# A change to a kernel

A Trainium2 kernel in Tile. Each change is traced through the code before it is run; then its result is given, and at the end why.

## The reference

~~~python
import numpy as np
import jax
import jax.numpy as jnp
def _softmax(x, axis=-1):
    return jax.nn.softmax(x, axis=axis)
def _gelu(x):
    return jax.nn.gelu(x, approximate=True)
def _silu(x):
    return jax.nn.silu(x)
def _sigmoid(x):
    return jax.nn.sigmoid(x)
def _layernorm(x, axis=-1, eps=1e-05):
    m = jnp.mean(x, axis=axis, keepdims=True)
    v = jnp.var(x, axis=axis, keepdims=True)
    return (x - m) / jnp.sqrt(v + eps)
def _scatter_add(tgt, idx, src, axis=0):
    return tgt.at[idx].add(src)
def _segment_sum(src, seg, n):
    return jax.ops.segment_sum(src, seg, n)
kernel_name = 'mk_macaron_d1_jaxref_r4_e671de'
def setup_inputs(seed: int=0):
    np.random.seed(seed)
    _w = jnp.asarray
    def _L0_attn_setup():
        import jax, jax.numpy as jnp
        import numpy as np
        EMB, HEADS = (256, 16)
        S = EMB // HEADS
        key = jax.random.key(seed)
        ks = jax.random.split(key, 7)
        b, t = (2, 512)
        sc = 0.02
        return {'x': jax.random.normal(ks[0], (b, t, EMB), jnp.float32), 'W_down': jax.random.normal(ks[1], (EMB, EMB), jnp.float32) * sc, 'tokeys': jax.random.normal(ks[2], (HEADS, S, S), jnp.float32) * sc, 'toqueries': jax.random.normal(ks[3], (HEADS, S, S), jnp.float32) * sc, 'tovalues': jax.random.normal(ks[4], (HEADS, S, S), jnp.float32) * sc, 'W_unify': jax.random.normal(ks[5], (EMB, EMB), jnp.float32) * sc, 'b_unify': jax.random.normal(ks[6], (EMB,), jnp.float32) * sc}
    _L0_attn_in = _L0_attn_setup()
    def _L0_ffn_setup():
        import jax, jax.numpy as jnp
        import numpy as np
        E = 8
        C = 320
        D = 256
        H = 1024
        B, S = (4, 512)
        key = jax.random.key(seed)
        ks = jax.random.split(key, 12)
        sc = 0.02
        return {'input': jax.random.normal(ks[0], (B, S, D), jnp.float32), 'router_w': jax.random.normal(ks[1], (D, E), jnp.float32) * sc, 'router_b': jnp.zeros((E,), jnp.float32), 'w1': jax.random.normal(ks[2], (E, D, H), jnp.float32) * sc, 'b1': jnp.zeros((E, H), jnp.float32), 'w2': jax.random.normal(ks[3], (E, H, D), jnp.float32) * sc, 'b2': jnp.zeros((E, D), jnp.float32), 'ow1': jax.random.normal(ks[4], (D, H), jnp.float32) * sc, 'ob1': jnp.zeros((H,), jnp.float32), 'ow2': jax.random.normal(ks[5], (H, D), jnp.float32) * sc, 'ob2': jnp.zeros((D,), jnp.float32)}
    _L0_ffn_in = _L0_ffn_setup()
    _d = {'L0_attn_x': _L0_attn_in['x'], 'L0_attn_W_down': _L0_attn_in['W_down'], 'L0_attn_tokeys': _L0_attn_in['tokeys'], 'L0_attn_toqueries': _L0_attn_in['toqueries'], 'L0_attn_tovalues': _L0_attn_in['tovalues'], 'L0_attn_W_unify': _L0_attn_in['W_unify'], 'L0_attn_b_unify': _L0_attn_in['b_unify'], 'L0_ffn_router_w': _L0_ffn_in['router_w'], 'L0_ffn_router_b': _L0_ffn_in['router_b'], 'L0_ffn_w1': _L0_ffn_in['w1'], 'L0_ffn_b1': _L0_ffn_in['b1'], 'L0_ffn_w2': _L0_ffn_in['w2'], 'L0_ffn_b2': _L0_ffn_in['b2'], 'L0_ffn_ow1': _L0_ffn_in['ow1'], 'L0_ffn_ob1': _L0_ffn_in['ob1'], 'L0_ffn_ow2': _L0_ffn_in['ow2'], 'L0_ffn_ob2': _L0_ffn_in['ob2']}
    _x0 = _d['L0_attn_x']
    _d['L0_attn_x'] = jax.random.normal(jax.random.fold_in(jax.random.key(seed), 1), (8, 1024, 256), dtype=_x0.dtype)
    del _x0
    return _d
def reference(L0_attn_x, L0_attn_W_down, L0_attn_tokeys, L0_attn_toqueries, L0_attn_tovalues, L0_attn_W_unify, L0_attn_b_unify, L0_ffn_router_w, L0_ffn_router_b, L0_ffn_w1, L0_ffn_b1, L0_ffn_w2, L0_ffn_b2, L0_ffn_ow1, L0_ffn_ob1, L0_ffn_ow2, L0_ffn_ob2):
    def _L0_attn_ref(x, W_down, tokeys, toqueries, tovalues, W_unify, b_unify):
        import jax, jax.numpy as jnp
        import numpy as np
        EMB, HEADS = (256, 16)
        S = EMB // HEADS
        b, t, e = x.shape
        h, s = (HEADS, S)
        scale = s ** (-0.25)
        xd = (x @ W_down).reshape(b, t, h, s)
        keys = jnp.einsum('bthk,hik->bthi', xd, tokeys) * scale
        queries = jnp.einsum('bthk,hik->bthi', xd, toqueries) * scale
        values = jnp.einsum('bthk,hik->bthi', xd, tovalues)
        dot = jnp.einsum('bqhs,bkhs->bhqk', queries, keys)
        attn = jax.nn.softmax(dot, axis=-1)
        out = jnp.einsum('bhqk,bkhs->bqhs', attn, values).reshape(b, t, e)
        return out @ W_unify + b_unify
    def _L0_ffn_ref(input, router_w, router_b, w1, b1, w2, b2, ow1, ob1, ow2, ob2):
        import jax, jax.numpy as jnp
        import numpy as np
        E = 8
        C = 320
        D = 256
        H = 1024
        B, S = (4, 512)
        Bq, Sq, Dq = input.shape
        N = Bq * Sq
        xf = input.reshape(N, Dq)
        probs = jax.nn.softmax(xf @ router_w + router_b, axis=-1)
        eid = jnp.argmax(probs, axis=-1)
        onehot = jax.nn.one_hot(eid, E, dtype=xf.dtype)
        rank = (jnp.cumsum(onehot, axis=0)[jnp.arange(N), eid] - 1.0).astype(jnp.int32)
        valid = rank < C
        pos = jnp.where(valid, rank, 0)
        vmask = valid.astype(xf.dtype)[:, None]
        buf = jnp.zeros((E, C, Dq), xf.dtype).at[eid, pos].add(xf * vmask)
        h = jax.nn.relu(jnp.einsum('ecd,edh->ech', buf, w1) + b1[:, None, :])
        y = jnp.einsum('ech,ehd->ecd', h, w2) + b2[:, None, :]
        y_tok = y[eid, pos] * vmask
        yov = jax.nn.relu(xf @ ow1 + ob1) @ ow2 + ob2
        out = y_tok + yov * (1.0 - vmask)
        return out.reshape(Bq, Sq, Dq)
    x = L0_attn_x
    x = x + 0.5 * _L0_ffn_ref(_layernorm(x, axis=-1), L0_ffn_router_w, L0_ffn_router_b, L0_ffn_w1, L0_ffn_b1, L0_ffn_w2, L0_ffn_b2, L0_ffn_ow1, L0_ffn_ob1, L0_ffn_ow2, L0_ffn_ob2)
    x = x + _L0_attn_ref(_layernorm(x, axis=-1), L0_attn_W_down, L0_attn_tokeys, L0_attn_toqueries, L0_attn_tovalues, L0_attn_W_unify, L0_attn_b_unify)
    x = x + 0.5 * _L0_ffn_ref(_layernorm(x, axis=-1), L0_ffn_router_w, L0_ffn_router_b, L0_ffn_w1, L0_ffn_b1, L0_ffn_w2, L0_ffn_b2, L0_ffn_ow1, L0_ffn_ob1, L0_ffn_ow2, L0_ffn_ob2)
    return x
_drawn_inputs = setup_inputs
def setup_inputs(seed=0):
    import zlib
    import numpy as np
    out = dict(_drawn_inputs(seed))
    spreads = {'L0_ffn_router_b': (0.0, 0.1),
     'L0_ffn_b1': (0.0, 0.285),
     'L0_ffn_b2': (0.0, 0.1),
     'L0_ffn_ob1': (0.0, 0.1),
     'L0_ffn_ob2': (0.0, 0.1)}
    factors = {'L0_attn_W_down': 8.0,
     'L0_attn_tokeys': 8.0,
     'L0_attn_toqueries': 8.0,
     'L0_attn_tovalues': 8.0,
     'L0_attn_W_unify': 8.0,
     'L0_attn_b_unify': 7.205}
    for name, (base, spread) in spreads.items():
        noise = np.random.default_rng([zlib.crc32(name.encode()), seed]).standard_normal(out[name].shape)
        drawn = base * np.exp(spread * noise) if base else spread * noise
        out[name] = jnp.asarray(drawn.astype(out[name].dtype))
    for name, factor in factors.items():
        out[name] = (out[name] * factor).astype(out[name].dtype)
    return out
~~~

## The kernel

This version passes the check below. Parts that the changes do not touch are left out, as marked.

~~~python
# ... lines 1 to 5 stand in the diff
from concourse._compat import with_exitstack
from concourse.ap import dram_disjoint_views
from concourse.masks import make_identity
F32 = mybir.dt.float32
I32 = mybir.dt.int32
F32R = mybir.dt.float32r
AF = mybir.ActivationFunctionType
ALU = mybir.AluOpType
AX = mybir.AxisListType
P = 128
B, T, D = 8, 1024, 256
N = B * T
NT = N // P
TB = T // P
KC = D // P
E, CAP, H = 8, 320, 1024
MC = H // P
SLOTS = E * CAP
REST = N - CAP
SURE = N - SLOTS
ROWS = SLOTS + REST
WIDE = 512
TAIL = 448
HEADS, S = 16, 16
# ... lines 30 to 35 stand in the diff
    ctx: ExitStack, tc, x_in, w_down, bdq, bdk, bdv, wu, b_unify,
    router_w, router_b, w1, b1t, w2, b2, ow1, ob1t, ow2, ob2, out,
):
    nc = tc.nc
    PSUM, DRAM = bass.MemoryType.PSUM, bass.MemoryType.DRAM
# ... lines 41 to 54 stand in the diff
            yield
    xs = [const.tile([P, TB, D], F32, tag=f"x{b}", name=f"x{b}") for b in range(B)]
    def load_x(b, src=x_in):
        nc.sync.dma_start(out=xs[b], in_=src[b].rearrange("(t p) d -> p t d", p=P))
    for b in range(3):
        load_x(b)
    def xt(t):
        return xs[t // TB][:, t % TB, :]
    def load(name, src, shape, pool=const):
        t = pool.tile(shape, F32, tag=name, name=name)
        nc.scalar.dma_start(out=t, in_=src)
        return t
    rw_sb = load("rw", router_w.rearrange("(k p) e -> p k e", p=P), [P, KC, E])
    rb_sb = load("rb", router_b.partition_broadcast(P), [P, E])
    b1_sb = load("b1", b1t, [P, E * MC])
    ob1_sb = load("ob1", ob1t, [P, MC])
    ob2_sb = load("ob2", ob2.partition_broadcast(P), [P, D])
    nc.gpsimd.tensor_scalar(ob2_sb, ob2_sb, 0.5, None, ALU.mult)
    ident = const.tile([P, P], F32, tag="ident", name="ident")
# ... lines 74 to 77 left out
    with tc.tile_pool(name="setup", bufs=1) as once:
        before = once.tile([P, P], F32, tag="before", name="before")
# ... lines 80 to 85 left out
    first = const.tile([P, E], F32, tag="first", name="first")
# ... lines 87 to 91 left out
    bufs = [dram.tile([ROWS, W], F32, tag=f"buf{f}", name=f"buf{f}") for f in range(2)]
    after_first = dram.tile([N, D], F32, tag="after_first", name="after_first")
    ahead_of_last = dram.tile([N, D], F32, tag="ahead", name="ahead_of_last")
    def clear(f, zero):
        for at, end in ((0, SLOTS), (SLOTS + SURE, ROWS)):
            nc.sync.dma_start(
                out=bufs[f][at:end, :].rearrange("(p r) d -> p r d", r=20),
                in_=zero[: (end - at) // 20].unsqueeze(1).to_broadcast(
                    [(end - at) // 20, 20, W]
                ),
            )
    small = ctx.enter_context(tc.tile_pool(name="small", bufs=3))
    ARRAY, DVE, POOL = 0, 1, 2
# ... lines 105 to 135 left out
    def norm_stats(name, b, mean, rstd):
        for _ in norm_steps(name, b, mean, rstd):
            pass
    def normed(pool, tag, name, t, mean, rstd, on=None, numbered=False):
        xn = pool.tile([P, W if numbered else D], F32, tag=tag, name=name)
# ... lines 141 to 147 left out
    def transposed(pool, tag, name, rows):
        width = sum(n for _, n in rows)
        ps = big(f"pt_{name}").rearrange("p (k c) -> p k c", k=KC)
        at = 0
        for r, n in rows:
            for k in range(KC):
                nc.tensor.transpose(
                    ps[:, k, at : at + n], r[:n, k * P : (k + 1) * P], ident[:n, :n]
                )
            at += n
        to = pool.tile([P, KC, width], F32, tag=tag, name=name)
        nc.scalar.copy(to, ps[:, :, :width])
        return to
    class Sized:
        def __init__(self, pool, sizes, other):
            self.pool, self.sizes, self.other = pool, sizes, other
        def tile(self, shape, dtype, tag, name):
            if tag not in self.sizes:
# ... lines 166 to 173 stand in the diff
    sums = []
    for i in range(2):
        t = const.tile([P, 4 + TB, E], F32, tag=f"sums{i}", name=f"sums{i}")
        nc.gpsimd.memset(t, 0.0)
        sums.append(t)
    def sums_before(vec, whole, width):
        a, b = (t[:, :, :width] for t in sums)
        nc.vector.tensor_copy(a[:, 5:, :], whole[:, : TB - 1, :])
        for step in (1, 2, 4):
            vec.tensor_tensor(b[:, 4:, :], a[:, 4:, :], a[:, 4 - step : -step, :], ALU.add)
            a, b = b, a
        return a[:, 4:, :]
    class Layer:
        def __init__(self, f):
            self.f = f
            def kept(name, shape, dtype=F32):
                return const.tile(shape, dtype, tag=f"{name}{f}", name=f"{name}{f}")
            self.mean = kept("mean", [P, NT])
            self.rstd = kept("rstd", [P, NT])
            self.slot = kept("slot", [P, NT], I32)
            self.count = kept("count", [P, 1], I32)
            self.seen = kept("seen", [P, E], F32R)
            self.lost = kept("lost", [P, 1], F32R)
            nc.vector.memset(self.seen.bitcast(F32), 0.0)
            nc.vector.memset(self.lost.bitcast(F32), 0.0)
            self.views = dram_disjoint_views(bufs[f], NT)
            self.old = ahead_of_last if f else x_in.rearrange("b t d -> (b t) d")
            new = out.rearrange("b t d -> (b t) d") if f else after_first
            self.new = dram_disjoint_views(new, ROWS // P + E)
        def of(self, t):
            return self.mean[:, t : t + 1], self.rstd[:, t : t + 1]
        def places(self, b, logits, pool, bank, vec):
            f, r = self.f, f"{self.f}_{b}"
            def wide(name, dtype=F32):
                return pool.tile([P, TB, E], dtype, tag="wide", name=f"{name}{r}")
            def one(name, dtype=F32):
                return pool.tile([P, TB], dtype, tag="one", name=f"{name}{r}")
# ... lines 211 to 240 left out
            count = pool.tile([P, E], F32, tag="count", name=f"counted{r}")
# ... lines 242 to 267 left out
            count = pool.tile([P, 1], F32, tag="count", name=f"lost{r}")
            nc.vector.tensor_reduce(count, past.bitcast(F32), AX.X, ALU.add)
            vec.tensor_tensor(self.lost, self.lost.bitcast(F32), count, ALU.add)
            if b == B - 1:
                yield ARRAY
                ps = bank(f"count{f}")
                nc.tensor.matmul(
                    ps[:, :E], lhsT=ones_r, rhs=self.lost.to_broadcast([P, E]),
                    start=True, stop=True,
                )
                nc.vector.tensor_copy(self.count, ps[:, :1])
            yield POOL
        def at(self, t):
            return bass.IndirectOffsetOnAxis(ap=self.slot[:, t : t + 1], axis=0)
        def send(self, t, xn):
            nc.gpsimd.indirect_dma_start(
                out=self.views[t], out_offset=self.at(t), in_=xn, in_offset=None,
                bounds_check=ROWS - 1, oob_is_err=True,
# ... lines 286 to 292 stand in the diff
                for t in range(b * TB + 4 * q, b * TB + 4 * q + 4):
# ... lines 294 to 302 stand in the diff
                        nc.tensor.matmul(
                            pl[:, at : at + E],
                            lhsT=xnt[:, k, i * P : (i + 1) * P],
                            rhs=rw_sb[:, k, :],
                            start=(k == 0),
                            stop=(k == KC - 1),
                        )
            logits = pool.tile([P, TB, E], F32, tag="logits", name=f"logits{self.f}_{b}")
            nc.vector.tensor_tensor(
                logits,
                pl[:, : TB * E].rearrange("p (t e) -> p t e", e=E),
# ... lines 314 to 425 stand in the diff
                    nc.gpsimd.iota(
                        zero[:, D : D + 1].bitcast(I32), pattern=[[1, 1]], base=N,
                        channel_multiplier=1,
                    )
                    clear(0, zero)
# ... lines 431 to 474 stand in the diff
            for i in range(2):
# ... lines 476 to 501 stand in the diff
            [(kind, int(h)) for kind, h in order.split()] for order in (
                "s0 s1 m2 m3 s0 s1 m2 m3 s0 s1", "s2 s3 m0 m1 s2 s3 m0 m1 s2 s3"
            )
        ]
        ORDER_OF_LAST = [("s", h) for _ in range(3) for h in range(4)]
        def bank(name):
            return use.sc.tile([P, 512], F32, tag="sc", name=name)
        def bank_v(name):
            return use.pm.tile([P, 512], F32, tag="pm", name=name)
        vps, V = [], S + 1
        for i in range(2):
            vp = kept.tile([P, TB * HEADS * V + S], F32, tag=f"vp{i}", name=f"vp{i}")
            nc.gpsimd.memset(vp, 1.0)
# ... lines 515 to 536 stand in the diff
        ]
        mrows = [dram.tile([P, 32], F32, tag=f"mrows{i}", name=f"mrows{i}") for i in range(4)]
        qts, kts, halves, outs_t, outs = {}, {}, {}, {}, {}
        def rows_transposed(name, b, mean, rstd, used):
            def rows(q):
                return [
                    normed(
                        use.pool, "xn", f"{name}_{b}_{t}", b * TB + t, mean[:, t : t + 1],
                        rstd[:, t : t + 1], nc.gpsimd,
# ... lines 546 to 552 left out
                to = use.pool.tile([P, KC, 512], F32, tag="xnt", name=f"T{name}_{b}_{q}")
# ... lines 554 to 564 left out
        def prepare(b):
# ... lines 566 to 573 left out
            def project(q, xnt):
                cols = slice(q * 512, (q + 1) * 512)
                xd = use.pool.tile([P, KC, 512], F32, tag="xd", name=f"xd{b}_{q}")
# ... lines 577 to 595 left out
                for m in range(KC):
# ... lines 597 to 602 left out
                    whole = use.pool.tile([P, 512], F32, tag="whole", name=f"whole_{b}_{q}_{m}")
# ... lines 604 to 607 left out
                for t in range(4 * q, 4 * q + 4, 2):
                    ps = bank(f"pv_{b}_{t}")
                    for i in range(2):
                        at = (t % 4 + i) * P
                        for m in range(KC):
                            nc.tensor.matmul(
                                ps[:, i * D + m * P : i * D + (m + 1) * P],
                                lhsT=xd[:, m, at : at + P],
                                rhs=bdv_sb[:, m, :],
                                start=True,
                                stop=True,
                            )
                    nc.scalar.copy(
                        vps[b % 2][:, : TB * HEADS * V].rearrange(
                            "p (t h s) -> p t h s", h=HEADS, s=V
                        )[:, t : t + 2, :, :S],
                        ps.rearrange("p (t h s) -> p t h s", h=HEADS, s=S),
# ... lines 625 to 630 stand in the diff
                    yield POOL
# ... lines 632 to 639 stand in the diff
                )
            nc.sync.dma_start(out=qt.bitcast(F32), in_=qrows[b][rows].rearrange("r c t -> (r c) t"))
        def lowest(n, q):
            ts = slice(4 * q, 4 * q + 4)
            low = use.pool.tile([P, 4, 4], F32, tag="lowest", name=f"lowest_{n}_{q}")
            both = use.pool.tile([P, 4, 4, 2], F32, tag="lowboth", name=f"lowboth_{n}_{q}")
            high = both.bitcast(F32R)[:, :, :, 0]
            for to in (low, high):
                nc.vector.tensor_tensor(
                    to, halves[n][:, ts, 0, :], halves[n][:, ts, 1, :], ALU.min
                )
            nc.vector.tensor_tensor(both[:, :, :, 1], low, both[:, :, :, 0], ALU.subtract)
            def spread():
                turned = use.pool.tile([P, 32], F32, tag="lowturned", name=f"lowturned_{n}_{q}")
                nc.vector.transpose(out=turned, in_=both.rearrange("p t h i -> p (t h i)"))
                at = (2 * n + q) % 4
                nc.sync.dma_start(out=mrows[at], in_=turned)
                nc.sync.dma_start(
                    out=ms[at].bitcast(F32)[0 : P : S, :].rearrange("c (b j) -> c b j", j=32),
                    in_=mrows[at].rearrange("(b c) j -> c b j", b=16),
                )
            later.append(spread)
        def passes(n, m, u, order, todo):
# ... lines 663 to 693 left out
                    ex = use.pool.tile([P, 512], F32, tag="ex", name=f"ex_{n}_{u}_{h}")
# ... lines 695 to 709 left out
                avs[n, q] = use.av.tile([P, 512], F32, tag="av", name=f"av_{n}_{q}")
# ... lines 711 to 724 left out
            turned = use.pool.tile([P, 512], F32, tag="turned", name=f"turned_{n}_{q}")
            nc.vector.transpose(out=turned, in_=avs[n, q])
            by = turned.rearrange("p (j r) -> p j r", r=32)
            rec = use.pool.tile([P, 16], F32, tag="rec", name=f"rec_{n}_{q}")
# ... lines 729 to 742 left out
                o = outs[b, g // 2, q] = use.pool.tile([P, 512], F32, tag="ho", name=f"ho_{n}_{q}")
# ... lines 744 to 771 left out
            logits = use.pool.tile([P, TB, E], F32, tag="logits", name=f"logits1_{b}")
# ... lines 773 to 800 left out
        def stats(b):
            sl = slice(b * TB, (b + 1) * TB)
            yield from norm_steps(f"a{b}", b, amean[:, sl], arstd[:, sl])
        later = []
        def afterwards(n=0):
            for _ in range(len(later) - n):
                later.pop(0)()
        beside = []
        def due(kind):
            return min((w for w in beside if w[1] == kind), key=lambda w: w[0], default=None)
        def step(kind):
            work = due(kind)
            if work is None:
                return
            try:
                work[1] = next(work[2]) or ARRAY
            except StopIteration:
                beside.remove(work)
        def done_by(n):
            while any(by <= n for by, _, _ in beside):
                for kind in (POOL, DVE, ARRAY):
                    if any(by <= n and what == kind for by, what, _ in beside):
                        step(kind)
        def queue(n):
            b, g = divmod(n, G)
            if n + 2 < PAIRS:
                fetch(n + 2)
            if g == 0:
                if b > 0:
# ... lines 830 to 855 stand in the diff
                    weigh(*last, parts=parts)
            for n in range(PAIRS):
                ahead = n + 1 < PAIRS
                queue(n)
                for u in range(UNITS):
                    todo = {}
                    old = len(later)
                    slots = SLOTS_OF[n % G < 2]
                    if ahead:
                        passes(n, n + 1, u, ORDERS[0], todo)
                        other = u % TB in slots[0] and due(ARRAY) is not None
                        whole = other or u % TB < 2
# ... lines 868 to 873 left out
                    else:
                        passes(n, None, u, ORDER_OF_LAST, todo)
                        weighed()
                        other = False
# ... lines 878 to 883 left out
                    if not other:
                        step(POOL)
                    last = (n, u, [todo["ex", h] for h in range(4)])
                    afterwards(len(later) - old)
                    if ahead and u % TB == TB - 1:
                        lowest(n + 1, u // TB)
                if ahead:
                    done_by(n)
            weighed()
            afterwards()
# ... lines 894 to 947 stand in the diff
def kernel(**inputs):
    import numpy as _np
    import concourse.bacc as _bacc
    import concourse.tile as _tile
    from concourse import mybir as _mybir
    from concourse.bass_utils import run_bass_kernel_spmd as _run
    a = {k.split("_", 2)[2]: _np.ascontiguousarray(v) for k, v in inputs.items()}
    def blocks(w, groups, apart):
        to = _np.zeros((P, groups, P), w.dtype)
        per = HEADS // groups
        for h in range(HEADS):
            r, c = (h % 8) * S, (h % per) * apart
            to[r : r + S, h // per, c : c + S] = w[h].T
        return to
# ... lines 962 to 986 left out
    for name, v in arrays.items():
        feed[f"in_{name}_dram"] = v
        args.append(
            nc.dram_tensor(
# ... lines 991 to 993 left out
    for i, (shape, dtype) in enumerate(_OUTS):
        dt = _mybir.dt.from_np(_np.dtype(dtype))
        args.append(nc.dram_tensor(f"out_{i}_dram", shape, dt, kind="ExternalOutput").ap())
# ... lines 997 to 1001 left out
~~~

## The check

Each version is built for the chip and then run in the instruction-level simulator with its race detector on. The run must end, and the outputs must be finite and agree with the reference within bounds. A version can fail by a data race, a semaphore race, a deadlock, NaN or inf, wrong values, a read of memory that it has not written, or a refusal by the build. The simulator fills memory that was never written with NaN and refuses most reads of bytes that still belong to an earlier tile. Tile gives a tile its slot at its first write; tiles of one tag take their slots in the order in which the code first writes them, while other ready work may be reordered; a deadlock over slots is found when the kernel is built.

## Change 1, to the kernel above

~~~diff
--- before.py
+++ after.py
@@ -1,5 +1,5 @@
 from contextlib import ExitStack, contextmanager
-from itertools import islice
+from itertools import chain, islice
 import concourse.bass as bass
 import concourse.tile as tile
 from concourse import mybir
@@ -30,6 +30,7 @@
 G = HEADS // 4
 EPS = 1e-5
 W = D + 4
+BESIDE = 8
 AHEAD = 5
 @with_exitstack
 def macaron(
@@ -41,14 +42,15 @@
     const = ctx.enter_context(tc.tile_pool(name="const", bufs=1))
     dram = ctx.enter_context(tc.tile_pool(name="dram", bufs=1, space=DRAM))
     psum = {}
+    ordered = {mybir.EngineType.PE, mybir.EngineType.Activation, mybir.EngineType.DVE}
     def big(name):
         return psum["big"].tile([P, 1024], F32, tag="big", name=name)
     def acc(name):
         return psum["acc"].tile([P, 512], F32, tag="acc", name=name)
     @contextmanager
-    def two_sizes(name):
+    def two_sizes(name, bigs):
         with tc.tile_pool(
-            name=f"{name}_big", bufs=3, space=PSUM, reuse_waits="tile"
+            name=f"{name}_big", bufs=bigs, space=PSUM, reuse_waits="tile"
         ) as psum["big"], tc.tile_pool(
             name=f"{name}_acc", bufs=2, space=PSUM, reuse_waits="tile"
         ) as psum["acc"]:
@@ -166,8 +168,8 @@
                 return self.other.tile(shape, dtype, tag=tag, name=name)
             return self.pool.tile(shape, dtype, tag=tag, name=name, bufs=self.sizes[tag])
     @contextmanager
-    def space(name, sizes, other=None):
-        with tc.tile_pool(name=name, bufs=1, reuse_waits="tile") as pool:
+    def space(name, sizes, other=None, side=None):
+        with tc.tile_pool(name=name, bufs=1, side=side, reuse_waits="tile") as pool:
             yield Sized(pool, sizes, other)
     amean = const.tile([P, NT], F32, tag="amean", name="amean")
     arstd = const.tile([P, NT], F32, tag="arstd", name="arstd")
@@ -286,7 +288,7 @@
             )
         def route(self, pool, b):
             sl = slice(b * TB, (b + 1) * TB)
-            norm_stats(f"f{self.f}_{b}", b, self.mean[:, sl], self.rstd[:, sl])
+            yield from norm_steps(f"f{self.f}_{b}", b, self.mean[:, sl], self.rstd[:, sl])
             pl = acc(f"pl_{self.f}_{b}")
             rows = []
             for q in range(TB // 4):
@@ -294,9 +296,11 @@
                     rows.append(
                         normed(pool, "send", f"rn_{self.f}_{t}", t, *self.of(t), numbered=True)
                     )
+                yield
                 xnt = transposed(
                     pool, "xnt", f"rT_{self.f}_{b}_{q}", [(r, P) for r in rows[4 * q :]]
                 )
+                yield
                 for i in range(4):
                     at = (4 * q + i) * E
                     for k in range(KC):
@@ -314,112 +318,114 @@
                 rb_sb.unsqueeze(1).to_broadcast([P, TB, E]),
                 ALU.add,
             )
-            for _ in self.places(b, logits, pool, acc, nc.vector):
-                pass
+            yield from self.places(b, logits, pool, acc, nc.vector)
             for i, xn in enumerate(rows):
                 self.send(b * TB + i, xn)
-        def hidden(self, pool, tag, name, wa, xnt, width, bias):
-            hs = []
-            for m in range(0, MC, 2):
-                ps = big(f"ph_{name}_{m}")
-                for i in range(2):
-                    for k in range(KC):
-                        nc.tensor.matmul(
-                            ps[:, i * 512 : i * 512 + width],
-                            lhsT=wa[:, k, (m + i) * P : (m + i + 1) * P],
-                            rhs=xnt[:, k, :],
-                            start=(k == 0),
-                            stop=(k == KC - 1),
-                        )
-                h = pool.tile([P, 2, width], F32, tag=tag, name=f"h_{name}_{m}")
-                nc.scalar.activation(
-                    h[:, 0, :], ps[:, :width], AF.Relu, bias=bias[:, m : m + 1]
-                )
-                nc.vector.tensor_scalar(
-                    h[:, 1, :], ps[:, 512 : 512 + width], bias[:, m + 1 : m + 2], 0.0,
-                    ALU.add, ALU.max,
-                )
-                hs += [h[:, 0, :], h[:, 1, :]]
-            return hs
-        def load(self, pool, name, at, count):
-            rows = []
-            for c in range(0, count, P):
+        def load(self, pool, name, at, count, weights, bias, after):
+            rows, olds = [], []
+            ids = pool.tile([P, WIDE // P], I32, tag="ids", name=f"ids_{name}")
+            for i, c in enumerate(range(0, count, P)):
                 n = min(P, count - c)
-                r = pool.tile([P, W], F32, tag="rows", name=f"rows_{name}_{c}")
+                r = pool.tile([P, W], F32, tag="rows", name=f"rows_{name}_{i}")
                 nc.sync.dma_start(out=r[:n, :], in_=bufs[self.f][at + c : at + c + n, :])
                 rows.append((r, n))
-            return rows
-        def block(self, pool, name, rows, weights, bias, after):
-            wa, wb = weights
-            count = sum(n for _, n in rows)
-            xnt = transposed(pool, "xet", f"bT_{name}", rows)
-            def tokens(r, n):
-                return dict(
-                    at=bass.IndirectOffsetOnAxis(ap=r[:n, D : D + 1].bitcast(I32), axis=0),
+            for i, (r, n) in enumerate(rows):
+                nc.gpsimd.tensor_copy(ids[:n, i : i + 1], r[:n, D : D + 1].bitcast(I32))
+                old = pool.tile([P, D], F32, tag="old", name=f"old_{name}_{i}")
+                nc.gpsimd.indirect_dma_start(
+                    out=old[:n, :], out_offset=None, in_=self.old,
+                    in_offset=bass.IndirectOffsetOnAxis(ap=ids[:n, i : i + 1], axis=0),
                     bounds_check=N - 1, oob_is_err=False,
                 )
-            olds = []
-            for i, (r, n) in enumerate(rows):
-                old = pool.tile([P, D], F32, tag="old", name=f"old_{name}_{i}")
-                by = tokens(r, n)
-                nc.gpsimd.indirect_dma_start(
-                    out=old[:n, :], out_offset=None, in_=self.old, in_offset=by.pop("at"), **by
-                )
                 olds.append(old)
-            hs = self.hidden(pool, "he", name, wa, xnt, count, bias)
-            for (r, n), old in zip(rows, olds):
-                nc.vector.tensor_tensor(old[:n, :], old[:n, :], after[:n, :], ALU.add)
-            for i, ((r, n), old) in enumerate(zip(rows, olds)):
-                c = i * P
-                ps = acc(f"pe_{name}_{c}")
-                for m in range(MC):
-                    nc.tensor.matmul(
-                        ps[:n, :D], lhsT=hs[m][:, c : c + n], rhs=wb[:, m, :],
-                        start=(m == 0), stop=(m == MC - 1),
-                    )
-                y = pool.tile([P, D], F32, tag="y", name=f"y_{name}_{c}")
-                nc.vector.scalar_tensor_tensor(
-                    y[:n, :], ps[:n, :D], 0.5, old[:n, :], ALU.mult, ALU.add
-                )
-                by = tokens(r, n)
-                nc.gpsimd.indirect_dma_start(
-                    out=self.new.pop(0), out_offset=by.pop("at"), in_=y[:n, :], in_offset=None,
-                    **by,
-                )
+            return name, rows, ids, olds, weights, bias, after
+        def blocks(self, pool, those):
+            those = iter(those)
+            one, xnt = next(those, None), None
+            while one is not None:
+                name, rows, ids, olds, (wa, wb), bias, after = one
+                width = sum(n for _, n in rows)
+                if xnt is None:
+                    xnt = transposed(pool, "xet", f"bT_{name}", rows)
+                    yield
+                following = next(those, None)
+                for (_, n), old in zip(rows, olds):
+                    nc.vector.tensor_tensor(old[:n, :], old[:n, :], after[:n, :], ALU.add)
+                hs = []
+                for m in range(0, MC, 2):
+                    ps = big(f"ph_{name}_{m}")
+                    for i in range(2):
+                        for k in range(KC):
+                            nc.tensor.matmul(
+                                ps[:, i * 512 : i * 512 + width],
+                                lhsT=wa[:, k, (m + i) * P : (m + i + 1) * P],
+                                rhs=xnt[:, k, :],
+                                start=(k == 0),
+                                stop=(k == KC - 1),
+                            )
+                    h = pool.tile([P, 2, width], F32, tag="he", name=f"h_{name}_{m}")
+                    nc.scalar.activation(
+                        h[:, 0, :], ps[:, :width], AF.Relu, bias=bias[:, m : m + 1]
+                    )
+                    nc.vector.tensor_scalar(
+                        h[:, 1, :], ps[:, 512 : 512 + width], bias[:, m + 1 : m + 2], 0.0,
+                        ALU.add, ALU.max,
+                    )
+                    hs += [h[:, 0, :], h[:, 1, :]]
+                    yield
+                if following is not None:
+                    xnt = transposed(pool, "xet", f"bT_{following[0]}", following[1])
+                for i, ((_, n), old) in enumerate(zip(rows, olds)):
+                    ps = acc(f"pe_{name}_{i}")
+                    for m in range(MC):
+                        nc.tensor.matmul(
+                            ps[:n, :D], lhsT=hs[m][:, i * P : i * P + n], rhs=wb[:, m, :],
+                            start=(m == 0), stop=(m == MC - 1),
+                        )
+                    y = pool.tile([P, D], F32, tag="y", name=f"y_{name}_{i}")
+                    nc.vector.scalar_tensor_tensor(
+                        y[:n, :], ps[:n, :D], 0.5, old[:n, :], ALU.mult, ALU.add
+                    )
+                    nc.gpsimd.indirect_dma_start(
+                        out=self.new.pop(0),
+                        out_offset=bass.IndirectOffsetOnAxis(ap=ids[:n, i : i + 1], axis=0),
+                        in_=y[:n, :], in_offset=None, bounds_check=N - 1, oob_is_err=False,
+                    )
+                    yield
+                one = following
         def expert(self, pool, e):
             name = f"{self.f}_{e}"
             wa = pool.tile([P, KC, H], F32, tag="wa", name=f"wa_{name}")
             wb = pool.tile([P, MC, D], F32, tag="wb", name=f"wb_{name}")
-            nc.sync.dma_start(out=wa, in_=w1[e].rearrange("(k p) f -> p k f", p=P))
-            nc.sync.dma_start(out=wb, in_=w2[e].rearrange("(m p) d -> p m d", p=P))
             bb = pool.tile([P, D], F32, tag="bb", name=f"bb_{name}")
             nc.sync.dma_start(out=bb, in_=b2[e].partition_broadcast(P))
             nc.gpsimd.tensor_scalar(bb, bb, 0.5, None, ALU.mult)
-            rows = self.load(pool, f"e{name}", e * CAP, CAP)
-            self.block(pool, f"e{name}", rows, (wa, wb), b1_sb[:, e * MC : (e + 1) * MC], bb)
-        def load_past(self, pool, at, width):
-            return at, self.load(pool, f"o{self.f}_{at}", SLOTS + at, width)
-        def past(self, pool, weights, loaded):
-            at, rows = loaded
-            self.block(pool, f"o{self.f}_{at}", rows, weights, ob1_sb, ob2_sb)
+            one = self.load(
+                pool, f"e{name}", e * CAP, CAP, (wa, wb), b1_sb[:, e * MC : (e + 1) * MC], bb
+            )
+            nc.sync.dma_start(out=wa, in_=w1[e].rearrange("(k p) f -> p k f", p=P))
+            nc.sync.dma_start(out=wb, in_=w2[e].rearrange("(m p) d -> p m d", p=P))
+            return one
         def feed_forward(self, start, following=None):
             f = self.f
             def sure(b):
                 return max(0, ((b + 1) * T - SLOTS) // WIDE)
-            with two_sizes(f"ps{f}"), space(
-                f"ffn{f}", {"oa": 1, "ob": 1, "he": 6, "rows": 12, "old": 8, "xet": 2, "y": 4,
-                            "zero": 1}
-            ) as main:
+            def run(steps):
+                for _ in steps:
+                    pass
+            with space(f"ffn{f}", {
+                "oa": 1, "ob": 1, "he": 4, "rows": 6, "old": 6, "ids": 4, "xet": 2, "y": 2, "zero": 1
+            }) as main:
                 oa = main.tile([P, KC, H], F32, tag="oa", name=f"oa{f}")
                 ob = main.tile([P, MC, D], F32, tag="ob", name=f"ob{f}")
-                def weights():
-                    nc.sync.dma_start(out=oa, in_=ow1.rearrange("(k p) f -> p k f", p=P))
-                    nc.sync.dma_start(out=ob, in_=ow2.rearrange("(m p) d -> p m d", p=P))
-                def past(loaded):
-                    for one in loaded:
-                        self.past(main, (oa, ob), one)
-                def load(start, stop):
-                    return [self.load_past(main, i * WIDE, WIDE) for i in range(start, stop)]
+                def past(at, width=WIDE):
+                    return self.load(
+                        main, f"o{f}_{at}", SLOTS + at, width, (oa, ob), ob1_sb, ob2_sb
+                    )
+                def rest():
+                    count = nc.values_load(self.count[0:1, 0:1], min_val=0, max_val=N)
+                    with tc.If(count > SURE):
+                        run(self.blocks(main, (past(at, TAIL) for at in range(SURE, REST, TAIL))))
                 if f == 0:
                     zero = main.tile([P, W], F32, tag="zero", name="zero")
                     nc.gpsimd.memset(zero, 0.0)
@@ -431,44 +437,42 @@
                     nc.sync.dma_start(out=after_first[:1, :], in_=zero[:1, :D])
                     for b in range(3, B):
                         load_x(b)
-                weights()
-                with space(f"route{f}", {
-                    "send": 16, "xnt": 2, "wide": 6, "one": 8, "logits": 2, "count": 2
-                }, main) as pool:
-                    loaded = load(0, 2) if start else []
-                    at = len(loaded)
-                    for b in range(start, B):
-                        last = b == B - 1
-                        if last and start:
-                            for _ in range(2):
-                                more = load(at, at + 2)
-                                at += 2
-                                past(loaded)
-                                loaded = more
-                            self.route(pool, b)
-                            past(loaded)
-                            loaded = load(at, sure(b - 1))
-                            past(loaded)
-                            at = sure(b - 1)
+                nc.sync.dma_start(out=oa, in_=ow1.rearrange("(k p) f -> p k f", p=P))
+                nc.sync.dma_start(out=ob, in_=ow2.rearrange("(m p) d -> p m d", p=P))
+                sizes = {"send": 16, "xnt": 2, "wide": 6, "one": 8, "logits": 2, "count": 2}
+                with two_sizes(f"ps{f}", 3):
+                    with space(f"route{f}", sizes, main) as pool:
+                        if f == 0:
+                            at, those = 0, []
+                            for b in range(B):
+                                run(self.route(pool, b))
+                                run(self.blocks(main, iter(those)))
+                                end = min(sure(b), BESIDE) if b < B - 1 else at
+                                those = [past(i * WIDE) for i in range(at, end)]
+                                at = end
                         else:
-                            self.route(pool, b)
-                            past(loaded)
-                            loaded = load(at, sure(b)) if not last else []
-                            at = max(at, sure(b)) if not last else at
-                with space(f"experts{f}", {"wa": 2, "wb": 2, "bb": 2}, main) as pool:
-                    for e in range(E):
-                        self.expert(pool, e)
+                            at = sure(B - 2)
+                            with tc.manual_schedule(engines=ordered):
+                                routing = self.route(pool, B - 1)
+                                for _ in self.blocks(main, (past(i * WIDE) for i in range(at))):
+                                    next(routing, None)
+                                run(routing)
+                    with space(f"experts{f}", {"wa": 2, "wb": 2, "bb": 2}, main) as pool:
+                        with tc.manual_schedule(engines=ordered):
+                            end = at if f == 0 else sure(B - 1)
+                            run(self.blocks(main, chain(
+                                (self.expert(pool, e) for e in range(E)),
+                                (past(i * WIDE) for i in range(at, end)),
+                            )))
+                    if f:
+                        rest()
                 if f == 0:
-                    following(
-                        main, lambda: past(load(at, at + 1)), lambda: past(load(at + 1, at + 2))
-                    )
-                    clear(1, zero)
-                else:
-                    past(load(at, at + 2))
-                count = nc.values_load(self.count[0:1, 0:1], min_val=0, max_val=N)
-                with tc.If(count > SURE):
-                    for more in range(SURE, REST, TAIL):
-                        past([self.load_past(main, more, TAIL)])
+                    with two_sizes(f"ps{f}_last", 2):
+                        following(self.blocks(
+                            main, (past(i * WIDE) for i in range(at, sure(B - 1)))
+                        ), main)
+                        clear(1, zero)
+                        rest()
     def attention_weights(once):
         wu_sb = once.tile([P, G // 2, D], F32, tag="wu", name="wu")
         for r in range(0, P, 2 * S):
@@ -476,26 +480,43 @@
                 nc.scalar.dma_start(
                     out=wu_sb[r + i * S : r + (i + 1) * S, :, :], in_=wu[r : r + S, i::2, :]
                 )
-        both = []
-        for name, bd in (("bdq", bdq), ("bdk", bdk)):
-            t = once.tile([P, KC, P], F32, tag=name, name=name)
-            for g in range(G):
-                nc.scalar.dma_start(
-                    out=t[:, g // 2, (g % 2) * 64 : (g % 2) * 64 + 64].rearrange(
-                        "p (h r) -> p h r", r=S
-                    ),
-                    in_=bd[:, g, :].rearrange("p (h r) -> p h r", r=2 * S)[:, :, :S],
-                )
-            both.append(t)
         return (
             load("wd", w_down.rearrange("(k p) m -> p k m", p=P), [P, KC, D], once),
-            *both,
             load("bdv", bdv, [P, KC, P], once),
             wu_sb,
             load("bu", b_unify.partition_broadcast(P), [P, D], once),
         )
+    def both_weights(bd_sb):
+        turn = []
+        with tc.tile_pool(name="both", bufs=1) as once, tc.tile_pool(
+            name="ps_both", bufs=3, space=PSUM
+        ) as banks:
+            def bank(name):
+                return banks.tile([P, 512], F32, tag="both", name=name)
+            for name, bd in (("q", bdq), ("k", bdk)):
+                w = once.tile([P, KC, P], F32, tag=f"w{name}", name=f"w{name}")
+                for g in range(G):
+                    nc.scalar.dma_start(
+                        out=w[:, g // 2, (g % 2) * 64 : (g % 2) * 64 + 64].rearrange(
+                            "p (h r) -> p h r", r=S
+                        ),
+                        in_=bd[:, g, :].rearrange("p (h r) -> p h r", r=2 * S)[:, :, :S],
+                    )
+                ps = bank(f"turn{name}")
+                for m in range(KC):
+                    nc.tensor.transpose(ps[:, m * P : (m + 1) * P], w[:, m, :], ident)
+                t = once.tile([P, KC, P], F32, tag=f"turn{name}", name=f"turn{name}")
+                nc.vector.tensor_copy(t, ps[:, : KC * P].rearrange("p (m c) -> p m c", m=KC))
+                turn.append(t)
+            ps = bank("both")
+            for m in range(KC):
+                nc.tensor.matmul(
+                    ps[:, m * P : (m + 1) * P], lhsT=turn[0][:, m, :], rhs=turn[1][:, m, :],
+                    start=True, stop=True,
+                )
+            nc.vector.tensor_copy(bd_sb, ps[:, : KC * P].rearrange("p (m c) -> p m c", m=KC))
     def attention(use, kept, weights, router):
-        wd_sb, bdq_sb, bdk_sb, bdv_sb, wu_sb, bu_sb = weights
+        wd_sb, bdv_sb, wu_sb, bu_sb = weights
         PAIRS, UNITS = B * G, 2 * TB
         SLOTS_OF = [((0, 1, 4), (2, 3, 5, 6)), ((0, 1, 3, 5), (2, 4, 6))]
         ORDERS = [
@@ -515,22 +536,7 @@
             vps.append(vp)
         ms = []
         bd_sb = kept.tile([P, KC, P], F32, tag="bd", name="bd")
-        def both_weights():
-            turn = []
-            for name, w in (("q", bdq_sb), ("k", bdk_sb)):
-                ps = bank(f"turn{name}")
-                for m in range(KC):
-                    nc.tensor.transpose(ps[:, m * P : (m + 1) * P], w[:, m, :], ident)
-                t = use.pool.tile([P, KC, P], F32, tag="xn", name=f"turn{name}")
-                nc.scalar.copy(t, ps[:, : KC * P].rearrange("p (m c) -> p m c", m=KC))
-                turn.append(t)
-            ps = bank("both")
-            for m in range(KC):
-                nc.tensor.matmul(
-                    ps[:, m * P : (m + 1) * P], lhsT=turn[0][:, m, :], rhs=turn[1][:, m, :],
-                    start=True, stop=True,
-                )
-            nc.scalar.copy(bd_sb, ps[:, : KC * P].rearrange("p (m c) -> p m c", m=KC))
+        both_weights(bd_sb)
         qrows = [dram.tile([D, 2, T], F32, tag=f"qrows{b}", name=f"qrows{b}") for b in range(B)]
         krows = [
             dram.tile([2, D, 2, T], F32, tag=f"krows{b}", name=f"krows{b}") for b in range(B)
@@ -625,6 +631,7 @@
                     )
                 yield
             yield from rows_transposed("an", b, mean, rstd, project)
+        def biased(b):
             for t in range(TB):
                 nc.gpsimd.tensor_tensor(xs[b][:, t, :], xs[b][:, t, :], bu_sb, ALU.add)
                 if t % 2:
@@ -632,8 +639,8 @@
         def fetch(n):
             b, g = divmod(n, G)
             rows = slice(g * 64, (g + 1) * 64)
-            qt = qts[n] = use.pool.tile([P, T], F32R, tag="q", name=f"q_{n}")
-            kt = kts[n] = use.pool.tile([P, 2, T], F32R, tag="k", name=f"k_{n}")
+            qt = qts[n] = use.pool.tile([P, T], F32R, tag=f"q{n % 3}", name=f"q_{n}")
+            kt = kts[n] = use.pool.tile([P, 2, T], F32R, tag=f"k{n % 3}", name=f"k_{n}")
             for i in range(2):
                 nc.sync.dma_start(
                     out=kt[:, i, :].bitcast(F32), in_=krows[b][i, rows].rearrange("r c t -> (r c) t")
@@ -830,26 +837,42 @@
                     beside.append([n, ARRAY, unify(b - 1)])
                 if b + 1 < B:
                     beside.append([n + 1, POOL, prepare(b + 1)])
+                    beside.append([n + 3, POOL, biased(b + 1)])
             if g == 1 and b > 0:
                 beside.append([n + 4, DVE, route(b - 1)])
-        def run():
+        def first_pair(others):
             for i in range(4):
                 m = use.pool.tile([P, 512], F32R, tag=f"m{i}", name=f"m{i}")
                 nc.gpsimd.memset(m.bitcast(F32), 0.0)
                 ms.append(m)
-            for b in range(AHEAD, B):
+            def steps():
+                yield from stats(0)
+                yield POOL
+                yield from prepare(0)
+                fetch(0)
+                for u in range(UNITS):
+                    yield ARRAY
+                    todo = {}
+                    for order in ORDERS:
+                        passes(None, 0, u, order, todo)
+                    if u % TB == TB - 1:
+                        lowest(0, u // TB)
+                    elif u % TB == 0:
+                        afterwards()
+                yield DVE
+                afterwards()
+            beside.append([0, DVE, steps()])
+            beside.append([1, POOL, biased(0)])
+            for b in range(1, AHEAD - 1):
+                beside.append([b + 1, DVE, stats(b)])
+            for _ in others:
+                for kind in (DVE, DVE, POOL, ARRAY, DVE, POOL, ARRAY):
+                    step(kind)
+            done_by(B)
+        def run():
+            for b in range(AHEAD - 1, B):
                 beside.append([G * (b - 1) - 1, DVE, stats(b)])
-            fetch(0)
             fetch(1)
-            for u in range(UNITS):
-                todo = {}
-                for order in ORDERS:
-                    passes(None, 0, u, order, todo)
-                step(POOL)
-                if u == TB - 1:
-                    lowest(0, 0)
-            lowest(0, 1)
-            afterwards()
             last = None
             def weighed(parts=(0, 1)):
                 if last is not None:
@@ -894,54 +917,49 @@
             done_by(PAIRS + G)
             for _ in unify(B - 1, TB // 2):
                 pass
-        def begin():
-            both_weights()
-            for _ in prepare(0):
-                pass
-        return begin, run
+        return first_pair, run
     layers = [Layer(0), Layer(1)]
     class Use:
         pool = sc = pm = av = None
     class Banks:
-        @staticmethod
-        def tile(shape, dtype, tag, name):
-            return acc(name)
+        def __init__(self, pool):
+            self.pool = pool
+        def tile(self, shape, dtype, tag, name):
+            return self.pool.tile(shape, dtype, tag="bank", name=name)
     use = Use()
-    begin, run = attention(use, const, attention_weights(const), layers[1])
+    first_pair, run = attention(use, const, attention_weights(const), layers[1])
     def reload(b):
         load_x(b, after_first.rearrange("(b t) d -> b t d", t=T))
-    def first_pair(main, nine, ten):
+    def beside_last(blocks, main):
+        for b in range(AHEAD - 1):
+            reload(b)
         sizes = {"xn": 4, "xnt": 1, "xd": 1, "kh": 1, "kl": 1, "qh": 1, "ql": 1, "whole": 1}
-        with space("first", sizes, main) as use.pool:
-            use.sc = Banks
-            for b in range(AHEAD):
-                if b == 0:
-                    for i in range(AHEAD - 1):
-                        reload(i)
-                if b == 1:
-                    begin()
-                    nine()
-                if b == AHEAD - 1:
-                    ten()
-                    reload(b)
-                sl = slice(b * TB, (b + 1) * TB)
-                norm_stats(f"a{b}", b, amean[:, sl], arstd[:, sl])
-    layers[0].feed_forward(0, first_pair)
-    for b in range(AHEAD, B):
-        reload(b)
+        with space("first", sizes, early) as use.pool, tc.tile_pool(
+            name="ps_first", bufs=2, space=PSUM, reuse_waits="tile"
+        ) as banks:
+            use.sc = use.pm = Banks(banks)
+            with tc.manual_schedule(engines=ordered):
+                first_pair(blocks)
     sizes = {
-        "ex": 8, "ho": 4, "xn": 4, "xnt": 1, "q": 3, "k": 3, "ot0": 1, "ot1": 1, "turned": 1,
-        "xd": 1, "whole": 1, "kh": 2, "kl": 2, "qh": 2, "ql": 2, "m0": 1, "m1": 1, "m2": 1,
-        "m3": 1, "lowest": 2, "lowboth": 2, "lowturned": 2, "halves": 2, "rec": 2, "logits": 1,
-        "wide": 3, "one": 6, "count": 2, "send": 2,
+        "q0": 1, "k0": 1, "m0": 1, "m1": 1, "m2": 1, "m3": 1, "lowest": 2, "lowboth": 2,
+        "lowturned": 2, "halves": 2,
     }
-    with space("attn", sizes) as use.pool, tc.tile_pool(
-        name="ps_sc", bufs=4, space=PSUM, reuse_waits="tile"
-    ) as use.sc, tc.tile_pool(
-        name="ps_pm", bufs=3, space=PSUM, reuse_waits="tile"
-    ) as use.pm, tc.tile_pool(name="ps_av", bufs=1, space=PSUM, reuse_waits="tile") as use.av:
-        ordered = {mybir.EngineType.PE, mybir.EngineType.Activation, mybir.EngineType.DVE}
-        with tc.manual_schedule(engines=ordered):
+    with space("early", sizes, side="right") as early:
+        layers[0].feed_forward(0, beside_last)
+        for b in range(AHEAD - 1, B):
+            reload(b)
+        sizes = {
+            "ex": 8, "ho": 4, "xn": 4, "xnt": 1, "q1": 1, "q2": 1, "k1": 1, "k2": 1, "ot0": 1,
+            "ot1": 1, "turned": 1, "xd": 1, "whole": 1, "kh": 2, "kl": 2, "qh": 2, "ql": 2,
+            "rec": 2, "logits": 1, "wide": 3, "one": 6, "count": 2, "send": 2,
+        }
+        with space("attn", sizes, early) as use.pool, tc.tile_pool(
+            name="ps_sc", bufs=4, space=PSUM, reuse_waits="tile"
+        ) as use.sc, tc.tile_pool(
+            name="ps_pm", bufs=3, space=PSUM, reuse_waits="tile"
+        ) as use.pm, tc.tile_pool(
+            name="ps_av", bufs=1, space=PSUM, reuse_waits="tile"
+        ) as use.av, tc.manual_schedule(engines=ordered):
             run()
     layers[1].feed_forward(B - 1)
 _OUTS = [((B, T, D), "float32")]
~~~

### Trace

1. The hunks, in the diff's order.
   - Imports `chain`; adds `BESIDE = 8`, `ordered`, a `bigs` count and a `side` argument.
   - `route` becomes a generator, with yields around `transposed` and through `places`.
   - `hidden`, `block` and `load_past` go. `load` now copies `ids` and gathers `old`, and `blocks` runs blocks with one block loaded ahead.
   - `feed_forward` has new tag sizes (`he` 4, `rows` 6, `old` 6, `ids` 4, `y` 2), manual schedules and a `rest()`.
   - `both_weights` moves to its own SBUF and PSUM pools and copies on the Vector engine.
   - The bias addition leaves `prepare` and becomes `biased(b)`. Tags `q` and `k` split into `q0..q2` and `k0..k2`.
   - `first_pair` runs stats, `prepare(0)` and the first pair's maxima beside the last blocks. `early` is a pool on the right side.

2. PSUM totals. A `big` tile is 1024 x 4 = 4096 bytes, two banks; an `acc` tile is one. `two_sizes(f"ps{f}", 3)` takes 3 x 2 + 2 = 8 banks. The last phase takes 2 x 2 + 2 = 6, and `ps_first` adds 2, giving 8. `ps_both` takes 3 and is closed before the others open. The attention phase takes 4 + 3 + 1 = 8. The totals fit.

3. Do six `rows` and six `old` slots deadlock with blocks of four? For a current block c and the following one f, f's row tiles 2 and 3 need c's rows 0 and 1. Their readers are `transposed` of c and the `ids` copies, both issued before `following = next(...)`. Old tiles f2 and f3 need c's old 0 and 1, last read by the `y` instructions 0 and 1. Those need `y` slots, freed by the preceding block's scatters, not by c's. Even if Pool issues f2 and f3 before c's scatters, y0 and y1 can be written, f2 and f3 run, and the scatters follow. No cycle.

4. `he` has 4 slots and a block writes 4 pairs. The next block's first pair waits for this block's `pe` matmuls, which precede it on the ordered PE. `xet` has 2 slots: one for the current block, one for the transpose before the `pe` matmuls. These close as well.

5. In layer 0's routing loop `sure(b)` gives 0, 0, 1, 3, 5, 7, 9, 11. With `BESIDE`, `end` is 0, 0, 1, 3, 5, 7, 8 and then stays 8. Two blocks loaded together ask for 8 rows and 8 olds of 6 slots. Tiles 6 and 7 wait for block one, whose compute needs only tiles 0 to 3, and no manual schedule is active there. `experts0` then covers past blocks 8 to 10, since the chain ends at `sure(B - 1)` = 11 only when f is 1; for f = 0 `end = at` = 8, and `following` receives 8, 9 and 10. `rest()` starts at SURE = 8192 - 2560 = 5632 = 11 x 512. Coverage is complete.

6. For f = 1, `at = sure(6)` = 9 and the experts' chain adds 9 and 10. `pl` holds one `acc` slot across yields while `pe` tiles use the other. Slots come from the free ones, and each `pe` is released by its `y` instruction, so this proceeds. The banks inside `places`, apart from that of `count{f}`, are in left-out lines.

7. The split tags: `fetch(0)` and every n with n % 3 = 0 take `q0`/`k0` from `early`; n % 3 = 1 or 2 finds `q1`, `q2`, `k1`, `k2` in `attn`. The `m`, `halves` and `low` tags are found in `early`, which outlives both phases. These lookups resolve.

8. Who orders `biased(0)` after the reads of `xs[0]`? It does `nc.gpsimd.tensor_tensor(xs[b][:, t, :], xs[b][:, t, :], bu_sb, ALU.add)` in place. Formerly the loop followed `yield from rows_transposed("an", b, mean, rstd, project)` inside one generator, so every normalised row had been traced before. Now the code has `beside.append([0, DVE, steps()])` and `beside.append([1, POOL, biased(0)])`, with no condition between them.

9. `due(kind)` takes the lowest key only among work whose present kind matches. The first trip over `(DVE, DVE, POOL, ARRAY, DVE, POOL, ARRAY)` advances `steps()` twice. If it then stands at DVE or ARRAY, `due(POOL)` can return only `biased(0)`. Its first `next` adds `bu` to t = 0 and 1, before `prepare(0)` has begun. The kinds yielded by `norm_steps` are in left-out lines, so this trip is not certain.

10. Does a printed line force the same situation later? `project` has the bare `yield` after the copy into `vps`, once per pair of t, twice for each q. `next(work[2]) or ARRAY` turns that into ARRAY. The sequence has only one ARRAY call between POOL calls, so with `steps()` left at ARRAY the next POOL call goes to `biased(0)`. Each call covers two t: calls 1 and 2 take t 0 to 3, calls 3 and 4 take t 4 to 7. `rows(1)` reads t = 4 to 7. Only an early read of those rows in the left-out lines 554 to 564 would save q = 1.

11. The same question arises in the main loop: `[n + 1, POOL, prepare(b + 1)]` stands beside `[n + 3, POOL, biased(b + 1)]`. The larger number does not hold `biased` back while `prepare` is ARRAY. `unify(b - 1)` has key n and takes ARRAY calls ahead of `prepare`, while `step(POOL)` keeps being called. Four calls finish `biased(b + 1)`, well inside a pair of 16 units. `done_by(n)` sets only a latest time, not an earliest one.

12. Would dependency tracking repair this? It follows traced order. If the addition is traced first, the later `normed` correctly waits for it and reads x + bu. There is no race, but the value is wrong: (x + bu - mean) x rstd. The factor on `b_unify` makes bu about 0.02 x 7.2 = 0.14 per column. The offset is shared by the affected tokens, so averaging in attention does not remove it from V, and it can also move the argmax of the second router.

13. The slot and bank counts close, apart from `places` and `passes`, whose bank use is for the most part in left-out lines. The strongest finding is the missing order between `biased` and `prepare`, reached by both schedules of `beside`. The forecast is finite output that disagrees with the reference. The doubt that remains is the unprinted yield kinds and the time at which `rows(1)` is read.

Verdict before the run: it gives wrong values (chance of passing: 35 in 100).

### Result

The version gave wrong values.

~~~text
output 0 (8, 1024, 256): relative error 9.934e-02 (under 2e-2 is asked for); farthest at (0, 574, 147): -5.475337028503418 for -1.7729703187942505
~~~

## Trying a fix

Steps 8 to 10 name the fault. Row 574 of batch 0 lies in t = 4, one of the tiles `rows(1)` normalises; 9.934e-02 fits x + bu entering there. Step 11's second place is mended too: `prepare(b)` now queues `biased(b)` when it ends.

~~~diff
--- before.py
+++ after.py
@@ -632,4 +632,5 @@
                 yield
             yield from rows_transposed("an", b, mean, rstd, project)
+            beside.append([max(1, G * b - 1), POOL, biased(b)])
         def biased(b):
             for t in range(TB):
@@ -838,5 +839,4 @@
                 if b + 1 < B:
                     beside.append([n + 1, POOL, prepare(b + 1)])
-                    beside.append([n + 3, POOL, biased(b + 1)])
             if g == 1 and b > 0:
                 beside.append([n + 4, DVE, route(b - 1)])
@@ -863,5 +863,4 @@
                 afterwards()
             beside.append([0, DVE, steps()])
-            beside.append([1, POOL, biased(0)])
             for b in range(1, AHEAD - 1):
                 beside.append([b + 1, DVE, stats(b)])
~~~

Every `normed` of a batch is now traced before its bias addition, in both schedules. The keys stay 1 and n + 3, so `done_by` still finishes each addition before `unify` of that batch is queued. No tile or bank is added. The remaining risk is a second numerical fault in the left-out lines, since a difference of 3.7 at one element is large; that weighs little. Chance of passing: 85 in 100.

The patched version passed the check.

The run confirms that tracing the additions after `prepare` cures the fault; the patched version was not run on a chip, and neither schedule's hunk was tested alone. A batch's additions can no longer be traced beside its own `prepare`, though they remain separate POOL work. The forecast's "Every `normed` of a batch" is too wide: the layer 1 router's calls read x after the addition, as intended. Attention's calls and those of the layer 0 router precede it.

## Why change 1 failed

A key in `beside` gives a latest time through `done_by`, and `due(kind)` compares keys only within one kind. Neither makes one generator wait for another that stands in `beside` with it at a different kind. Before the change, the place of the loop after `yield from rows_transposed(...)` in the same generator protected these lines. The rule comes from the code and from Tile's tracking, which keeps the traced order, even a wrong one. A chip would compute the same wrong normalisation (not run).

The trace in hindsight. The forecast was right. Steps 8, 9, 11 and 12 reached the cause; step 8 decided it by finding no condition between `biased(0)` and `steps()`.

Step 10 is false in "once per pair of t, twice for each q": the bare `yield` stands at the level of `for t in range(4 * q, 4 * q + 4, 2)`, outside it, so it comes once per q. One such ARRAY stop per q can still let a POOL call through, if an ARRAY or DVE call is the one that reaches it. A biased read in `rows(1)` needs other stops, in left-out lines.

Step 9's "advances `steps()` twice" rests on left-out lines: the second DVE call goes to `stats(1)` unless the first leaves `steps()` at DVE.

Step 5 is false in "`experts0` then covers past blocks 8 to 10": with `end = at = 8` the range is empty, and `following` receives 8, 9 and 10, as the step's own end says.

Steps 9, 10 and 11 rested partly on left-out yields. The failing result and the pass of the patched version together settle the doubt in step 13 about whether biased rows were read; they do not show whether both of the two schedules did it, or on which trip.

To carry over. When an in-place update is moved out of a generator into separately scheduled work, check what makes every old-value read traced first; a deadline key compared only within one kind of work gives no such order.
